# A change to a kernel

A Trainium2 kernel in raw Bass. Each change is traced through the code before it is run; then its result is given, and at the end why.

## The inputs

From the reference program:

~~~python
kernel_name = 'mk_lm_tower_d4_tok_ids512_r4_36b264'
~~~

The reference program's inputs, by name, type and shape:

~~~text
x: int32 [32, 128]
L0_tok_w: float32 [50257, 128]
L0_attn_ln1_w: float32 [4, 128]
L0_attn_ln1_b: float32 [4, 128]
L0_attn_ln2_w: float32 [4, 128]
L0_attn_ln2_b: float32 [4, 128]
L0_attn_s4_log_A_real: float32 [4, 2, 128, 32]
L0_attn_s4_A_imag: float32 [4, 2, 128, 32]
L0_attn_s4_C_re: float32 [4, 2, 128, 32]
L0_attn_s4_C_im: float32 [4, 2, 128, 32]
L0_attn_s4_log_dt: float32 [4, 2, 128]
L0_attn_s4_D: float32 [4, 2, 128]
L0_attn_s4_out_w: float32 [4, 2, 256, 128]
L0_attn_s4_out_b: float32 [4, 2, 256]
L0_attn_ff_w1: float32 [4, 1024, 128]
L0_attn_ff_b1: float32 [4, 1024]
L0_attn_ff_w2: float32 [4, 128, 512]
L0_attn_ff_b2: float32 [4, 128]
L0_ffn_ln1_g: float32 [128]
L0_ffn_ln1_b: float32 [128]
L0_ffn_wq: float32 [128, 128]
L0_ffn_wk: float32 [128, 128]
L0_ffn_wv: float32 [128, 128]
L0_ffn_wo: float32 [128, 128]
L0_ffn_ln2_g: float32 [128]
L0_ffn_ln2_b: float32 [128]
L0_ffn_wr: float32 [128, 64]
L0_ffn_w1: float32 [64, 128, 512]
L0_ffn_b1: float32 [64, 512]
L0_ffn_w2: float32 [64, 512, 128]
L0_ffn_b2: float32 [64, 128]
L1_attn_Wqkv: float32 [384, 128]
L1_attn_gamma: float32 [384]
L1_attn_beta: float32 [384]
L1_attn_Wproj: float32 [128, 128]
L1_attn_bproj: float32 [128]
L1_ffn_ln1_g: float32 [128]
L1_ffn_ln1_b: float32 [128]
L1_ffn_Wq: float32 [128, 128]
L1_ffn_bq: float32 [128]
L1_ffn_Wk: float32 [128, 128]
L1_ffn_bk: float32 [128]
L1_ffn_Wv: float32 [128, 128]
L1_ffn_bv: float32 [128]
L1_ffn_Wo: float32 [128, 128]
L1_ffn_bo: float32 [128]
L1_ffn_gate_W: float32 [128, 8]
L1_ffn_gate_b: float32 [8]
L1_ffn_W1: float32 [8, 128, 512]
L1_ffn_b1: float32 [8, 512]
L1_ffn_W2: float32 [8, 512, 128]
L1_ffn_b2: float32 [8, 128]
L2_attn_w_qkv: float32 [128, 384]
L2_attn_b_qkv: float32 [384]
L2_attn_w_out: float32 [128, 128]
L2_attn_b_out: float32 [128]
L2_ffn_Wg: float32 [128, 8]
L2_ffn_W1: float32 [8, 128, 128]
L2_ffn_b1: float32 [8, 128]
L2_ffn_W2: float32 [8, 128, 128]
L2_ffn_b2: float32 [8, 128]
L2_ffn_gamma: float32 [8, 128]
L2_ffn_beta: float32 [8, 128]
L3_attn_wq: float32 [128, 128]
L3_attn_bq: float32 [128]
L3_attn_wk: float32 [128, 128]
L3_attn_bk: float32 [128]
L3_attn_wv: float32 [128, 128]
L3_attn_bv: float32 [128]
L3_attn_wg: float32 [128, 128]
L3_attn_bg: float32 [128]
L3_ffn_gate_w: float32 [16, 128]
L3_ffn_re_w1: float32 [16, 128, 512]
L3_ffn_re_b1: float32 [16, 512]
L3_ffn_re_w2: float32 [16, 512, 128]
L3_ffn_re_b2: float32 [16, 128]
L3_ffn_se_w1: float32 [2, 128, 512]
L3_ffn_se_b1: float32 [2, 512]
L3_ffn_se_w2: float32 [2, 512, 128]
L3_ffn_se_b2: float32 [2, 128]
~~~

## The kernel

This version passes the check below. Parts that the changes do not touch are left out, as marked.

~~~python
from contextlib import ExitStack
import numpy as np
import concourse.bass as bass
from concourse import mybir
F32 = mybir.dt.float32
BF16 = mybir.dt.bfloat16
I32 = mybir.dt.int32
U32 = mybir.dt.uint32
ALU = mybir.AluOpType
ACT = mybir.ActivationFunctionType
AX_X = mybir.AxisListType.X
P = 128
B = 32
G = 4
NCH = B // G
W = G * P
EPS = 1e-5
HEADS = 8
HD = P // HEADS
DEPTH = 4
NL = 2 * DEPTH
# ... lines 22 to 36 left out
    return np.stack([cos, sin_nyq, sin, cos_nyq, inv_cos, inv_sin], axis=1).astype(np.float32)
COS, SIN_NYQ, SIN, COS_NYQ, INV_COS, INV_SIN = range(6)
class Core:
    def __init__(self, nc, ctx, ins):
        self.nc, self.ins = nc, ins
        sb = lambda name, shape, dt=F32: ctx.enter_context(nc.sbuf_tensor(name, shape, dt))
        self.h = sb("h", [P, B, P])
# ... lines 44 to 57 stand in the diff
    def __enter__(self):
        self.ctx.__enter__()
        return self
    def __exit__(self, *a):
        if self.sems and a[0] is None:
# ... lines 63 to 65 left out
    def sb(self, name, shape, dt=F32):
        return self.ctx.enter_context(self.nc.sbuf_tensor(f"{self.name}_{name}", shape, dt))
    def ps(self, name, shape, dt=F32):
        return self.ctx.enter_context(self.nc.psum_tensor(f"{self.name}_{name}", shape, dt))
    def sem(self, name):
        self.sems.append(self.nc.alloc_semaphore(f"{self.name}_{name}"))
        return self.sems[-1]
def chunk(t, c):
    return t[:, bass.ds(c * G, G), :]
# ... lines 75 to 77 left out
    nc, ins = core.nc, core.ins
# ... lines 79 to 82 left out
            def _(sp):
                with nc.allow_non_contiguous_dma("token ids, one column per sequence"):
                    sp.dma_start(ids[:, :], ins["x"].rearrange("b s -> s b")).then_inc(ids_in, 16)
                sp.dma_start(core.ident[:, :], ins["ident"]).then_inc(const_in, 16)
                sp.wait_ge(const_in, 16)
                sp.wait_ge(ids_in, 16)
            @block.gpsimd
            def _(pool):
                nc.gpsimd.memset(core.zero[:, :], 0.0)
                nc.gpsimd.memset(core.neg_half[:, :], -0.5).then_inc(const_set, 1)
                pool.wait_ge(const_set, 1)
def stage_norm(core, name, src=None, dst=None, rows=None):
    src, dst = src or core.h, dst or core.x
    nc = core.nc
    with Stage(core, name) as st:
# ... lines 98 to 100 left out
        stats_done, var_done, rstd_done, rows_in, centred = (st.sem(n) for n in (
# ... lines 102 to 105 left out
                def _(sp):
                    for k, row in enumerate(rows):
                        sp.dma_start(gain_bias[:, k, :], core.ins[row].partition_broadcast(P)).then_inc(rows_in, 16)
# ... lines 109 to 138 left out
            def _(pool):
                pool.wait_ge(var_done, 1)
                nc.gpsimd.tensor_tensor(rs[:, :], ve[:, :], core.neg_half[:, :], ALU.pow).then_inc(rstd_done, 1)
def s4_kernels(core, kf, ids):
    nc, ins = core.nc, core.ins
    N = NL * NS
    with Stage(core, "s4k") as st:
# ... lines 146 to 169 left out
        ps_t = st.ps("ps_t", [P, NL, P])
        ps_f = st.ps("ps_f", [P, 3, 512])
        raw_in, arg_done, trig_done, chain = (st.sem(n) for n in (
# ... lines 173 to 209 left out
            def _(act):
                act.wait_ge(arg_done, 1)
                nc.scalar.activation(flat(trig[:, :, :]), flat(red[:, :, :]), ACT.Sin).then_inc(trig_done, 1)
# ... lines 213 to 215 left out
                def then(*made):
                    made[-1].then_inc(chain, 1)
                    steps[0] += 1
                    dve.wait_ge(chain, steps[0])
# ... lines 220 to 379 left out
    def __init__(self, core, st, name=""):
        self.nc, self.core = core.nc, core
        self.stats = st.sb(name + "stats", [P, 2, G, 6])
        self.mv = st.sb(name + "mv", [P, 2, G, 2])
        self.ve, self.rs = st.sb(name + "ve", [P, 2, G]), st.sb(name + "rs", [P, 2, G])
        self.turn = st.sb(name + "turn", [P, 1])
        self.stats_done, self.var_done, self.rstd_done, self.centred = (
            st.sem(name + n) for n in ("stats_done", "var_done", "rstd_done", "centred"))
    def statistics(self, dve, x, n, k, free=True):
# ... lines 389 to 399 left out
    def rstd(self, pool, n, k):
        pool.wait_ge(self.var_done, n + 1)
        self.nc.gpsimd.tensor_tensor(self.rs[:, k, :], self.ve[:, k, :], self.core.neg_half[:, 0:G],
                                     ALU.pow).then_inc(self.rstd_done, 1)
# ... lines 404 to 435 left out
    nc, ins = core.nc, core.ins
# ... lines 437 to 462 left out
            def _(dve):
                dve.wait_ge(weights_in, 16 * (8 + DEPTH))
                nc.vector.tensor_scalar(out_w[:, :, 0:P], out_w[:, :, 0:P], 0.5, None, ALU.mult).then_inc(halved, 1)
                nc.vector.tensor_scalar(out_b[:, :, 0:P], out_b[:, :, 0:P], 0.5, None, ALU.mult).then_inc(halved, 1)
                dve.wait_ge(halved, 2)
        ps_a, ps_t, ps_o = st.ps("ps_a", [P, 2, 2, 512]), st.ps("ps_t", [P, 2, 512]), st.ps("ps_o", [P, 2, 512])
# ... lines 469 to 473 left out
            def _(sp):
                for d in range(DEPTH):
                    ff.load(sp, d)
            @block.tensor
            def _(pe):
                for d in range(DEPTH):
                    s4.tensor(pe, d)
                    ff.tensor(pe, d)
            @block.scalar
            def _(act):
                for d in range(DEPTH):
                    s4.scalar(act, d)
                    ff.scalar(act, d)
            @block.gpsimd
            def _(pool):
                for d in range(DEPTH):
                    s4.gpsimd(pool, d)
                    ff.gpsimd(pool, d)
            @block.vector
            def _(dve):
                for d in range(DEPTH):
                    s4.vector(dve, d)
                    ff.vector(dve, d)
                dve.wait_ge(ff.res_done, NCH * DEPTH)
S4_STEPS = 2 * NCH
def late(i, n, before=0):
    return not isinstance(i, int) or before + i >= n
class S4Pair:
    def __init__(self, core, st, u, dft, kf, out_w, out_b, norm_rows, ps_ri, ps_y, ps_z):
        self.nc, self.core, self.u, self.dft, self.kf = core.nc, core, u, dft, kf
        self.out_w, self.out_b, self.norm_rows = out_w, out_b, norm_rows
        self.ps_ri, self.ps_y, self.ps_z = ps_ri, ps_y, ps_z
        self.norm = Norm(core, st, "s4")
# ... lines 507 to 548 left out
        layer = (i & (S4_STEPS - 1)) // NCH + 2 * d
# ... lines 550 to 569 left out
    def statistics(self, dve, d, i):
        if d:
            dve.wait_ge(self.ff.res_done, NCH * (d - 1) + i + 1)
        self.norm.statistics(dve, chunk(self.core.x, i), NCH * d + i, i % 2)
# ... lines 574 to 585 left out
        layer = (i & (S4_STEPS - 1)) // NCH + 2 * d
# ... lines 587 to 596 left out
        layer = (i & (S4_STEPS - 1)) // NCH + 2 * d
# ... lines 598 to 606 left out
        N = S4_STEPS
# ... lines 608 to 633 left out
        nc, base, norm = self.nc, S4_STEPS * d, self.norm
# ... lines 635 to 674 left out
        self.nc, self.core, self.u, self.norm_cols, self.b1, self.b2 = core.nc, core, u, norm_cols, b1, b2
        self.ps_u, self.ps_t, self.ps_o = ps_u, ps_t, ps_o
        self.norm = Norm(core, st, "ff")
# ... lines 678 to 693 left out
        nc, core, base = self.nc, self.core, NCH * d
# ... lines 695 to 709 left out
    def statistics(self, dve, d, i):
        dve.wait_ge(self.xadd_done, NCH * d + i + 1)
        self.norm.statistics(dve, chunk(self.core.x, i), NCH * d + i, i % 2)
# ... lines 713 to 718 left out
        nc, core, base = self.nc, self.core, NCH * d
# ... lines 720 to 824 left out
class Attention:
    def __init__(self, core, name, src, wq, wk, wv, softmax, scale, wo=None, bq=None, bk=None, bv=None, bo=None,
                 affine=None, wg=None, bg=None, dst=None, sums=None, norm=None):
        self.norm_to, self.norm_rows = norm or (None, ())
        self.dst, self.sums = dst, sums
        self.core, self.name, self.src = core, name, src
# ... lines 831 to 834 left out
    def run(self):
        core, nc, ins = self.core, self.core.nc, self.core.ins
        softmax, src = self.softmax, self.src
        NU = 2 * B
        with Stage(core, self.name) as st:
# ... lines 840 to 846 left out
            rows = st.sb("rows", [P, 3, P])
# ... lines 848 to 875 left out
            with nc.Block() as block:
# ... lines 877 to 936 left out
                        pe.wait_ge(sem["exp"], n + 1)
# ... lines 938 to 1035 left out
                                             scale=self.att_scale).then_inc(sem["exp"], 1)
# ... lines 1037 to 1076 left out
                        pool.wait_ge(sem["exp"], n + 1)
# ... lines 1078 to 1108 left out
                def _(dve):
# ... lines 1110 to 1114 left out
                    def copy_v(c):
# ... lines 1116 to 1118 left out
                        to = v[:, c % 2, :, :, 0:HD]
# ... lines 1120 to 1138 left out
                            dve.wait_ge(sem["exp"], n - 1)
# ... lines 1140 to 1154 left out
                    def normalise(b):
                        c, g = b // G, b % G
                        dve.wait_ge(sem["pv"], 2 * b + 2)
                        got = ps_o[:, b % 2, 0:HEADS * values].rearrange("p (h e) -> p h e", e=values)
                        to = (o[:, c % 2, g, :] if self.dst is None else self.dst[:, b, :]).rearrange("p (h e) -> p h e", e=HD)
# ... lines 1160 to 1179 left out
                    def statistics(c):
                        dve.wait_ge(sem["out"], c + 1 if self.wo else G * (c + 1))
                        norm.statistics(dve, chunk(stream, c), c, c % 2)
                    def scale(c):
                        to = chunk(self.norm_to, c)
# ... lines 1185 to 1232 left out
BS = 256
BT = BS // P
C_L0 = 2 * (B * P * 2 // 64)
# ... lines 1236 to 1241 stand in the diff
    with Stage(core, name) as st:
        ps = st.ps("ps", [P, 2, 512])
        turned, copied = st.sem("turned"), st.sem("copied")
        with nc.Block() as block:
            @block.tensor
            def _(pe):
                for c in range(NCH):
                    if c >= 2:
                        pe.wait_ge(copied, c - 1)
                    for g in range(G):
                        last = nc.tensor.transpose(ps[:, c % 2, P * g:P * g + P], src[:, G * c + g, :], core.ident[:, :])
                    last.then_inc(turned, 1)
            @block.scalar
            def _(act):
                for c in range(NCH):
                    act.wait_ge(turned, c + 1)
# ... lines 1258 to 1268 stand in the diff
                scatter=True):
    nc, ins, E, K = core.nc, core.ins, r.experts, r.k
    cols = B * E
    nbank = -(-cols // 512)
    width = min(cols, 512)
    with Stage(core, name) as st:
        w = st.sb("w", [P, E])
        bias = st.sb("bias", [P, 1, E])
        iota = st.sb("iota", [P, 1, P])
        tri, tri_bf = st.sb("tri", [P, P]), st.sb("tri_bf", [P, P], BF16)
        ones_bf = st.sb("ones_bf", [P, P], BF16)
        lg, pr = st.sb("lg", [P, B, E]), st.sb("pr", [P, B, E])
        mx, z, rz = (st.sb(n, [P, B]) for n in ("mx", "z", "rz"))
        top, idx = st.sb("top", [P, B, 8]), st.sb("idx", [P, B, 8], U32)
# ... lines 1283 to 1286 left out
        pos, picked = st.sb("pos", [P, B, E]), st.sb("picked", [P, B, E])
        posk, slot = st.sb("posk", [P, B, K]), st.sb("slot", [P, B, K])
        drop, spare = st.sb("drop", [P, B, K]), st.sb("spare", [P, B, K])
# ... lines 1290 to 1304 stand in the diff
            @block.tensor
            def _(pe):
                pe.wait_ge(sem["in"], 16 * loads)
                per = width // E
# ... lines 1309 to 1311 left out
                last.then_inc(sem["mm"], 1)
                pe.wait_ge(sem["counted"], 1)
# ... lines 1314 to 1318 left out
                nc.tensor.matmul(ps_l[:, 0, 0:E], ones_bf[:, :], cum[:, B, :], start=True, stop=True).then_inc(sem["pos"], 1)
            @block.scalar
            def _(act):
                if over == "probs":
                    act.wait_ge(sem["sub"], 1)
                    nc.scalar.activation(flat(pr[:, :, :]), flat(lg[:, :, :]), ACT.Exp).then_inc(sem["exp"], 1)
# ... lines 1325 to 1330 stand in the diff
                def then(*i):
                    i[-1].then_inc(sem["chain"], 1)
                    made[0] += 1
                    dve.wait_ge(sem["chain"], made[0])
                tt, ts = nc.vector.tensor_tensor, nc.vector.tensor_scalar
                per_tile = lambda a: a[:, :].unsqueeze(2).broadcast_to((P, B, E))
# ... lines 1337 to 1342 stand in the diff
                    then(tt(lg[:, :, :], got, bias[:, :, :].broadcast_to((P, B, E)), ALU.add))
                else:
                    then(nc.vector.tensor_copy(lg[:, :, :], got))
                if over == "probs":
                    then(nc.vector.tensor_reduce(mx[:, :], lg[:, :, :], AX_X, ALU.max))
                    tt(lg[:, :, :], lg[:, :, :], per_tile(mx), ALU.subtract).then_inc(sem["sub"], 1)
                    dve.wait_ge(sem["exp"], 1)
# ... lines 1350 to 1367 left out
                           ALU.subtract).then_inc(sem["keyed"], 1)
                        dve.wait_ge(sem["keyed_exp"], 1)
# ... lines 1370 to 1387 left out
                        tt(cum[:, b + 1, :], cum[:, b, :], cnt[:, b, :], ALU.add).then_inc(sem["counted"], 1)
                    else:
                        then(tt(cum[:, b + 1, :], cum[:, b, :], cnt[:, b, :], ALU.add))
                dve.wait_ge(sem["pos"], 1)
# ... lines 1392 to 1407 left out
                else:
                    then(nc.vector.tensor_copy(pos[:, :, :], before))
                for k in range(K):
# ... lines 1411 to 1424 stand in the diff
                    then(nc.vector.tensor_copy(r.to[:, :, :], slot[:, :, :]))
# ... lines 1426 to 1444 stand in the diff
    if turns:
        with eng.Fori(0, turns) as turn:
# ... lines 1447 to 1450 left out
RING = 6
def stage_experts(core, name, r, blocks, packed, rows_in, func, grouped, norm=False):
    nc, ins = core.nc, core.ins
# ... lines 1454 to 1460 stand in the diff
        n_rows = 3 if norm else 1
        rows = st.sb("rows", [P, RING, n_rows, P])
        xt, mid = st.sb("xt", [P, 2, BS]), st.sb("mid", [P, 2, M, BS])
        yout = st.sb("yout", [P, RING, BT, P])
# ... lines 1465 to 1469 left out
        ps_t, ps_o = st.ps("ps_t", [P, 2, 512]), st.ps("ps_o", [P, 2, 512])
        ps_u = st.ps("ps_u", [P, 2, 2, 512])
        loaded = [st.sem(f"loaded{k}") for k in range(RING)]
        stored = [st.sem(f"stored{k}") for k in range(RING)]
        x_tr, x_t, up, acted, down, y_done, var_done, rstd_done = (st.sem(n) for n in (
            "x_tr", "x_t", "up", "acted", "down", "y_done", "var_done", "rstd_done"))
# ... lines 1476 to 1483 stand in the diff
            @block.sync
            def _(sp):
                def load(g, k):
                    if late(g, RING):
                        sp.wait_ge(y_done, g - RING + 1)
# ... lines 1489 to 1501 left out
            def _(pe):
                def turn(g, k):
                    pe.wait_ge(loaded[k], 16 * per * (g // RING + 1))
# ... lines 1505 to 1511 stand in the diff
                    if late(g, 2):
# ... lines 1513 to 1541 left out
            def _(act):
# ... lines 1543 to 1561 left out
                ring(act, RING, N - 1, RING, body)
# ... lines 1563 to 1572 stand in the diff
                        nc.vector.tensor_tensor(yout[:, k, :, :], got, row(0), ALU.add).then_inc(y_done, 1)
# ... lines 1574 to 1577 left out
                    nc.vector.tensor_tensor(raw[:, j, :, :], got, row(0), ALU.add).then_inc(raw_done, 1)
                    dve.wait_ge(raw_done, g + 1)
                    for t in range(BT):
                        last = nc.vector.bn_stats(stats[:, j, t, :], raw[:, j, t, :])
                    last.then_inc(stats_done, 1)
                    dve.wait_ge(stats_done, g + 1)
# ... lines 1584 to 1586 left out
                    last.then_inc(aggr_done, 1)
                    dve.wait_ge(aggr_done, g + 1)
                    nc.vector.tensor_scalar(ve[:, j, :], mv[:, j, :, 1], EPS, None, ALU.add).then_inc(var_done, 1)
# ... lines 1590 to 1596 stand in the diff
                                                              scalar=mv[:, j, t, 0:1], in1=rows[:, k, 1, :],
                                                              op0=ALU.subtract, op1=ALU.mult)
                    last.then_inc(centred, 1)
                    dve.wait_ge(centred, g + 1)
# ... lines 1601 to 1613 left out
                if norm:
                    normalise(N - 1, (N - 1) % RING)
            @block.gpsimd
# ... lines 1617 to 1623 stand in the diff
                                            ALU.pow).then_inc(rstd_done, 1)
# ... lines 1625 to 1636 left out
                ring(pool, RING, N, RING, body)
# ... lines 1638 to 1673 stand in the diff
                if add is not None:
                    for c in range(NCH):
                        nc.vector.tensor_tensor(chunk(core.h, c), chunk(core.h, c), chunk(add, c), ALU.add).then_inc(added, 1)
# ... lines 1677 to 1695 stand in the diff
                    dve.wait_ge(normed, NCH)
def stage_twice_normed(core, name, xn):
    nc = core.nc
    with Stage(core, name) as st:
        first, second = Norm(core, st, "first"), Norm(core, st, "second")
        added, normed, twice = st.sem("added"), st.sem("normed"), st.sem("twice")
        with nc.Block() as block:
# ... lines 1703 to 1716 left out
            def _(dve):
                for c in range(NCH + 3):
# ... lines 1719 to 1723 left out
                    if 1 <= c <= NCH:
                        first.scale(dve, chunk(core.x, c - 1), chunk(core.h, c - 1), c - 1, (c - 1) % 2).then_inc(normed, 1)
# ... lines 1726 to 1729 left out
def stage_l0_ffn(core):
    nc, ins = core.nc, core.ins
    with Stage(core, "l0f") as st:
        xn = st.sb("xn", [P, B, P])
# ... lines 1734 to 1746 stand in the diff
        t = st.sb("t", [P, B, P])
# ... lines 1748 to 1770 stand in the diff
    with Stage(core, name) as st:
        w1s, w2s = st.sb("w1", [P, S, M * P]), st.sb("w2", [P, S, M, P])
        b1s, b2s = st.sb("b1", [P, S, M]), st.sb("b2", [P, S, P])
# ... lines 1774 to 1785 stand in the diff
                sp.dma_start(w2s[:, :, :, :], w2.rearrange("s (m p) d -> p s m d", p=P)).then_inc(loaded, 16)
                sp.dma_start(b1s[:, :, :], b1.rearrange("s p m -> p s m")).then_inc(loaded, 16)
                sp.dma_start(b2s[:, :, :], b2.partition_broadcast(P)).then_inc(loaded, 16)
                sp.wait_ge(loaded, 64)
# ... lines 1790 to 1814 left out
            @block.scalar
# ... lines 1816 to 1821 stand in the diff
                        if m == 0 and n >= 2:
                            act.wait_ge(down, n - 1)
                        nc.scalar.activation(mid[:, n % 2, m, :], ps_u[:, q % 4, :], ACT.Gelu,
                                             bias=b1s[:, n % S, m:m + 1]).then_inc(acted, 1)
            @block.vector
            def _(dve):
# ... lines 1828 to 1831 left out
                nc.vector.tensor_scalar(b2s[:, 0, :], b2s[:, 0, :], 1.0 / S, None, ALU.mult).then_inc(scaled, 1)
                dve.wait_ge(scaled, 2)
                for c in range(NCH):
                    last = tt(chunk(core.h, c), chunk(core.h, c), b2s[:, 0:1, :].broadcast_to((P, G, P)), ALU.add)
# ... lines 1836 to 1841 stand in the diff
                        dve.wait_ge(added, n)
                    nc.vector.scalar_tensor_tensor(out=chunk(core.h, c), in0=bank4(ps_o[:, n % 2, :]), scalar=1.0 / S,
                                                   in1=chunk(core.h, c), op0=ALU.mult, op1=ALU.add).then_inc(added, 1)
                dve.wait_ge(added, S * N)
# ... lines 1846 to 1852 stand in the diff
            stage_route(core, "l3f_rt", r, xt, core.x, ins["L3_ffn_gate_wT"], gate="softmax", scatter=False)
# ... lines 1854 to 1860 stand in the diff
    nc, ins = core.nc, core.ins
    T = B * P
    with Stage(core, "l1a") as st:
        spikes = st.sb("spikes", [P, 3, T], BF16)
        tie_up = st.sb("tie_up", [P, 1])
        with Stage(core, "l1p") as s1:
# ... lines 1867 to 1874 left out
            ps_t, ps_m = s1.ps("ps_t", [P, 2, 512]), s1.ps("ps_m", [P, 2, 3, 512])
# ... lines 1876 to 1879 left out
                def _(sp):
                    sp.dma_start(w[:, :], ins["L1_attn_WqkvT"]).then_inc(sem["in"], 16)
                    with nc.allow_non_contiguous_dma("one value per feature"):
                        for k, n in enumerate(("L1_attn_gamma", "L1_attn_beta")):
                            sp.dma_start(gamma_beta[:, k, :], ins[n].rearrange("(m p) -> p m", p=P)).then_inc(sem["in"], 16)
                    sp.wait_ge(sem["in"], 48)
# ... lines 1886 to 1904 left out
                        last.then_inc(sem["mm"], 1)
# ... lines 1906 to 1928 left out
                def _(pool):
                    pool.wait_ge(sem["var"], 1)
                    nc.gpsimd.tensor_tensor(rs[:, :], ve[:, :], core.neg_half[:, 0:3], ALU.pow).then_inc(sem["rstd"], 1)
# ... lines 1932 to 1944 left out
                        dve.wait_ge(sem["mm"], c + 1)
# ... lines 1946 to 1954 left out
                    dve.wait_ge(sem["rstd"], 1)
# ... lines 1956 to 1989 left out
                def _(sp):
                    sp.dma_start(wp[:, :], ins["L1_attn_WprojT"]).then_inc(sem["in"], 16)
                    sp.dma_start(bias[:, :, :], ins["L1_attn_bproj"].unsqueeze(0).partition_broadcast(P)).then_inc(sem["in"], 16)
                    sp.dma_start(head_mask[:, :], ins["head_mask"]).then_inc(sem["in"], 16)
                    sp.wait_ge(sem["in"], 48)
# ... lines 1995 to 2058 left out
                        last.then_inc(sem["mm"], 1)
# ... lines 2060 to 2096 left out
                                act.wait_ge(sem["mm"], c - 2)
                            nc.scalar.copy(ot[:, (c - 1) % 2, :], ps_m[:, 0, :]).then_inc(sem["ot"], 1)
                    act.wait_ge(sem["o_tr"], NCH)
                    act.wait_ge(sem["mm"], NCH - 2)
# ... lines 2101 to 2126 left out
                        dve.wait_ge(sem["mm"], c + 1)
# ... lines 2128 to 2130 left out
                    def statistics(c):
                        dve.wait_ge(sem["out"], c + 1)
                        norm.statistics(dve, chunk(core.h, c), c, c % 2)
# ... lines 2134 to 2161 left out
    nc, ins = core.nc, core.ins
# ... lines 2163 to 2171 left out
                def _(dve):
                    nc.vector.memset(acc[:, :, :], 0.0)
                    nc.vector.memset(weight[:, :], 1.0).then_inc(ready, 1)
                    dve.wait_ge(ready, 1)
                    nc.vector.tensor_copy(go[:, :], weight[:, :]).then_inc(ready, 1)
                    dve.wait_ge(ready, 2)
# ... lines 2178 to 2184 left out
def l2_level_end(core, acc, z, ws, weight, go):
    nc = core.nc
    with Stage(core, "l2e") as st:
# ... lines 2188 to 2191 left out
        log_done, chain, total_done, all_done = (st.sem(n) for n in ("log_done", "chain", "total_done", "all_done"))
        with nc.Block() as block:
            @block.scalar
            def _(act):
                nc.scalar.activation(logz[:, :, :], z[:, :, :], ACT.Ln).then_inc(log_done, 1)
            @block.tensor
            def _(pe):
                pe.wait_ge(total_done, 1)
                nc.tensor.matmul(ps[:, 0:1], ones[:, :], total[:, :], start=True, stop=True).then_inc(all_done, 1)
# ... lines 2201 to 2203 left out
                def then(*i):
                    i[-1].then_inc(chain, 1)
                    made[0] += 1
                    dve.wait_ge(chain, made[0])
# ... lines 2208 to 2222 left out
def l2_out(core, acc):
    nc, ins = core.nc, core.ins
    with Stage(core, "l2o") as st:
        w, bias = st.sb("w", [P, P]), st.sb("bias", [P, 1, P])
        at = st.sb("at", [P, 2, W])
        ps_t, ps_o = st.ps("ps_t", [P, 2, 512]), st.ps("ps_o", [P, 2, 512])
        loaded, turned, copied, mm, biased, added = (st.sem(n) for n in ("loaded", "turned", "copied", "mm", "biased", "added"))
        norm, normed = Norm(core, st), st.sem("normed")
        with nc.Block() as block:
            @block.sync
            def _(sp):
                sp.dma_start(w[:, :], ins["L2_attn_w_out"]).then_inc(loaded, 16)
                sp.dma_start(bias[:, :, :], ins["L2_attn_b_out"].unsqueeze(0).partition_broadcast(P)).then_inc(loaded, 16)
                sp.wait_ge(loaded, 32)
# ... lines 2237 to 2257 left out
            def _(act):
                for c in range(NCH):
                    act.wait_ge(turned, c + 1)
                    if c >= 2:
                        act.wait_ge(mm, c - 1)
                    nc.scalar.copy(at[:, c % 2, :], ps_t[:, c % 2, :]).then_inc(copied, 1)
# ... lines 2264 to 2292 left out
        core = Core(nc, ctx, ins)
# ... lines 2294 to 2313 left out
def host_layout(inputs):
    a = {k: np.ascontiguousarray(v) for k, v in inputs.items()}
    out = {}
    put = lambda name, v: out.__setitem__(name, np.ascontiguousarray(v))
# ... lines 2318 to 2332 left out
    for layer, w1, b1, w2, rows in (("L0_ffn", "w1", "b1", "w2", ("b2",)), ("L1_ffn", "W1", "b1", "W2", ("b2",)),
# ... lines 2334 to 2336 left out
        E = w1.shape[0]
        w2 = w2.reshape(E, -1, P, P).transpose(0, 2, 1, 3).reshape(E, P, -1)
        put(layer + "_packed", np.concatenate([w1, w2, by_feature(b1)], axis=2))
# ... lines 2340 to 2345 stand in the diff
    for n, part in enumerate("qkv"):
# ... lines 2347 to 2357 left out
    arrays, ins = {}, {}
    for name, a in host_layout(inputs).items():
        arrays[f"in_{name}_dram"] = a
        ins[name] = nc.dram_tensor(f"in_{name}_dram", a.shape, mybir.dt.from_np(a.dtype), kind="ExternalInput").ap()
# ... lines 2362 to 2365 left out
~~~

## The check

Each version is built for the chip and then run in the instruction-level simulator with its race detector on. The run must end, and the outputs must be finite and agree with the reference within bounds. A version can fail by a data race, a semaphore race, a deadlock, NaN or inf, wrong values, a read of memory that it has not written, or a refusal by the build. The simulator fills memory that was never written with NaN and refuses most reads of bytes that still belong to an earlier tile.

## Change 1, to the kernel above

~~~diff
--- before.py
+++ after.py
@@ -44,14 +44,15 @@
         self.x = sb("x", [P, B, P])
         self.ident = sb("ident", [P, P])
         self.neg_half = sb("neg_half", [P, B])
-        self.slots_in = nc.dram_tensor("slots_in", (SLOTS, P), F32).ap()
-        self.slots_out = nc.dram_tensor("slots_out", (SLOTS, P), F32).ap()
-        self.zero = sb("zero", [P, P])
+        self.slots_in = nc.dram_tensor("slots_in", (SLOTS, P + 1), F32).ap()
+        self.returned = nc.dram_tensor("returned", (MAX_K * B * P, P), F32).ap()
+        self.zero = sb("zero", [P, P + 1])
         self.zeroed = ctx.enter_context(nc.semaphore("zeroed"))
 def start_zeroing(core, sp):
-    n = SLOTS // P
-    sp.dma_start(core.slots_in.rearrange("(p n) d -> p n d", p=P),
-                 core.zero[:, :].unsqueeze(1).broadcast_to((P, n, P))).then_inc(core.zeroed, 16)
+    for rows, width in ((core.slots_in, P + 1), (core.returned, P)):
+        n = rows.shape[0] // P
+        sp.dma_start(rows.rearrange("(p n) d -> p n d", p=P),
+                     core.zero[:, 0:width].unsqueeze(1).broadcast_to((P, n, width))).then_inc(core.zeroed, 16)
 class Stage:
     def __init__(self, core, name):
         self.nc, self.name, self.ctx, self.sems = core.nc, name, ExitStack(), []
@@ -1236,6 +1237,8 @@
 assert C_L0 == BS
 def blocks_of(experts, k):
     return (B * P * k + experts * (BS - 1)) // BS
+MAX_K = 4
+TAG = 2 * MAX_K * B * P
 SLOTS = max(64, blocks_of(8, 1), blocks_of(8, 2), blocks_of(16, 4)) * BS
 def stage_transpose(core, name, src, dst):
     nc = core.nc
@@ -1258,11 +1261,11 @@
                     nc.scalar.copy(dst[:, W * c:W * c + W], ps[:, c % 2, :]).then_inc(copied, 1)
                 act.wait_ge(copied, NCH)
 class Routing:
-    def __init__(self, core, st, experts, k):
-        self.experts, self.k = experts, k
+    def __init__(self, core, st, experts, k, layer):
+        self.experts, self.k, self.tag = experts, k, TAG * (layer + 1)
         self.gates = st.sb("gates", [P, B, k])
         self.to = st.sb("to", [P, B, k], I32)
-        self.back = st.sb("back", [P, B, k], I32)
+        self.tags = st.sb("tags", [P, B, k])
         self.blocks = blocks_of(experts, k)
         self.block_expert = st.sb("block_expert", [P, self.blocks], I32)
 def stage_route(core, name, r, xt, x_rows, gate_w, gate_b=None, over="probs", gate="share", capacity=None,
@@ -1290,15 +1293,17 @@
         nb, end, start = st.sb("nb", [P, E]), st.sb("end", [P, E]), st.sb("start", [P, 1, E])
         past, which = st.sb("past", [P, r.blocks, E]), st.sb("which", [P, r.blocks])
         ps_l, ps_p = st.ps("ps_l", [P, nbank, 512]), st.ps("ps_p", [P, nbank, 512])
-        sem = {n: st.sem(n) for n in ("in", "mm", "sub", "exp", "chain", "counted", "pos", "placed", "scattered",
-                                      "keyed", "keyed_exp")}
-        loads = 3 + (gate_b is not None)
+        sem = {n: st.sem(n) for n in ("in", "mm", "sub", "exp", "chain", "counted", "pos", "placed", "keyed",
+                                      "keyed_exp")}
+        loads = 4 + (gate_b is not None)
+        sc = Scatter(core, st, r, x_rows) if scatter else None
         with nc.Block() as block:
             @block.sync
             def _(sp):
                 sp.dma_start(w[:, :], gate_w).then_inc(sem["in"], 16)
                 sp.dma_start(iota[:, :, :], ins["iota_row"].unsqueeze(1)).then_inc(sem["in"], 16)
                 sp.dma_start(tri[:, :], ins["tri"]).then_inc(sem["in"], 16)
+                sp.dma_start(r.tags[:, :, :], ins["tags"][:, :, 0:K]).then_inc(sem["in"], 16)
                 if gate_b is not None:
                     sp.dma_start(bias[:, :, :], gate_b.unsqueeze(0).partition_broadcast(P)).then_inc(sem["in"], 16)
                 sp.wait_ge(sem["in"], 16 * loads)
@@ -1325,6 +1330,9 @@
                 if gate == "softmax":
                     act.wait_ge(sem["keyed"], 1)
                     nc.scalar.activation(flat(topk[:, :, :]), flat(topm[:, :, :]), ACT.Exp).then_inc(sem["keyed_exp"], 1)
+                if sc:
+                    for b in range(B):
+                        sc.scalar(act, b)
             @block.vector
             def _(dve):
                 made = [0]
@@ -1337,6 +1345,7 @@
                 dve.wait_ge(sem["in"], 16 * loads)
                 nc.vector.tensor_copy(tri_bf[:, :], tri[:, :])
                 nc.vector.memset(ones_bf[:, :], 1.0)
+                ts(r.tags[:, :, :], r.tags[:, :, :], -float(r.tag), None, ALU.add)
                 dve.wait_ge(sem["mm"], 1)
                 got = ps_l[:, :, 0:width].rearrange("p n (b e) -> p (n b) e", e=E)
                 if gate_b is not None:
@@ -1411,14 +1420,12 @@
                     then(tt(picked[:, :, :], pos[:, :, :], oh[:, k, :, :], ALU.mult))
                     then(nc.vector.tensor_reduce(posk[:, :, k], picked[:, :, :], AX_X, ALU.add))
                 if capacity is None:
-                    nc.vector.tensor_copy(r.to[:, :, :], posk[:, :, :])
-                    then(nc.vector.tensor_copy(r.back[:, :, :], posk[:, :, :]))
+                    then(nc.vector.tensor_copy(r.to[:, :, :], posk[:, :, :]))
                 else:
                     then(ts(drop[:, :, :], posk[:, :, :], float(capacity), None, ALU.is_ge))
                     then(ts(posk[:, :, :], posk[:, :, :], float(capacity - 1), None, ALU.min))
                     then(nc.vector.scalar_tensor_tensor(out=slot[:, :, :], in0=idxf[:, :, :], scalar=float(capacity),
                                                         in1=posk[:, :, :], op0=ALU.mult, op1=ALU.add))
-                    then(nc.vector.tensor_copy(r.back[:, :, :], slot[:, :, :]))
                     then(ts(spare[:, :, :], slot[:, :, :], float(SLOTS), None, ALU.subtract))
                     then(tt(spare[:, :, :], spare[:, :, :], drop[:, :, :], ALU.mult))
                     then(tt(slot[:, :, :], slot[:, :, :], spare[:, :, :], ALU.subtract))
@@ -1426,19 +1433,42 @@
                     then(ts(drop[:, :, :], drop[:, :, :], -1.0, 1.0, ALU.mult, ALU.add))
                     then(tt(r.gates[:, :, :], r.gates[:, :, :], drop[:, :, :], ALU.mult))
                 nc.vector.memset(mx[:, :], 0.0).then_inc(sem["placed"], 1)
+                if sc:
+                    for b in range(B):
+                        sc.vector(dve, b)
             @block.gpsimd
             def _(pool):
                 pool.wait_ge(sem["placed"], 1)
-                pool.wait_ge(core.zeroed, 16)
-                if scatter:
-                    scatter_rows(core, pool, r, x_rows, sem["scattered"])
-def scatter_rows(core, pool, r, x_rows, scattered):
-    for b in range(B):
-        for k in range(r.k):
-            core.nc.gpsimd.indirect_dma_start(core.slots_in, bass.IndirectOffsetOnAxis(r.to[:, b, k:k + 1], 0),
-                                              x_rows[:, b, :], None, bounds_check=SLOTS - 1,
-                                              oob_is_err=False).then_inc(scattered, 16)
-    pool.wait_ge(scattered, 16 * B * r.k)
+                if sc:
+                    sc.gpsimd(pool)
+class Scatter:
+    STAGED = 4
+    def __init__(self, core, st, r, x_rows):
+        self.core, self.nc, self.r, self.x_rows = core, core.nc, r, x_rows
+        self.staged = st.sb("staged", [P, self.STAGED, r.k, P + 1])
+        self.copied, self.tagged, self.wrote = (st.sem(n) for n in ("copied", "tagged", "wrote"))
+    def free(self, eng, b):
+        if b >= self.STAGED:
+            eng.wait_ge(self.wrote, 16 * self.r.k * (b - self.STAGED + 1))
+    def scalar(self, act, b):
+        K = self.r.k
+        self.free(act, b)
+        self.nc.scalar.copy(self.staged[:, b % self.STAGED, :, 0:P],
+                            self.x_rows[:, b:b + 1, :].broadcast_to((P, K, P))).then_inc(self.copied, 1)
+    def vector(self, dve, b):
+        self.free(dve, b)
+        self.nc.vector.tensor_copy(self.staged[:, b % self.STAGED, :, P], self.r.tags[:, b, :]).then_inc(self.tagged, 1)
+    def gpsimd(self, pool):
+        K = self.r.k
+        pool.wait_ge(self.core.zeroed, 32)
+        for b in range(B):
+            pool.wait_ge(self.copied, b + 1)
+            pool.wait_ge(self.tagged, b + 1)
+            for k in range(K):
+                self.nc.gpsimd.indirect_dma_start(self.core.slots_in, bass.IndirectOffsetOnAxis(self.r.to[:, b, k:k + 1], 0),
+                                                  self.staged[:, b % self.STAGED, k, :], None, bounds_check=SLOTS - 1,
+                                                  oob_is_err=False).then_inc(self.wrote, 16)
+        pool.wait_ge(self.wrote, 16 * B * K)
 def ring(eng, lo, hi, size, body):
     assert lo % size == 0
     turns = (hi - lo) // size
@@ -1454,7 +1484,8 @@
     F = 2 * P + 1
     M = packed.shape[2] // F
     with Stage(core, name) as st:
-        weights, xin = st.sb("weights", [P, RING, M * F]), st.sb("xin", [P, RING, BT, P])
+        weights, xin = st.sb("weights", [P, RING, M * F]), st.sb("xin", [P, RING, BT, P + 1])
+        back = st.sb("back", [P, RING, BT], I32)
         w1s = weights[:, :, 0:M * P]
         w2s = weights[:, :, M * P:2 * M * P].rearrange("p k (m d) -> p k m d", d=P)
         b1s = weights[:, :, 2 * M * P:M * F]
@@ -1476,8 +1507,8 @@
         raw_done, stats_done, aggr_done, centred = (st.sem(n) for n in ("raw_done", "stats_done", "aggr_done", "centred"))
         N = blocks
         per = 3
+        last_row = r.k * B * P - 1
         buf = core.slots_in.rearrange("(n p) d -> p n d", p=P)
-        out = core.slots_out.rearrange("(n p) d -> p n d", p=P)
         def late(i, n):
             return not isinstance(i, int) or i >= n
         with nc.Block() as block:
@@ -1505,7 +1536,7 @@
                     if late(g, 2):
                         pe.wait_ge(x_t, g - 1)
                     for t in range(BT):
-                        last = nc.tensor.transpose(ps_t[:, k % 2, P * t:P * t + P], xin[:, k, t, :], core.ident[:, :])
+                        last = nc.tensor.transpose(ps_t[:, k % 2, P * t:P * t + P], xin[:, k, t, 0:P], core.ident[:, :])
                     last.then_inc(x_tr, 1)
                 def first(g, k):
                     pe.wait_ge(x_t, g + 1)
@@ -1563,10 +1594,14 @@
                 activate(N - 1, (N - 1) % RING)
             @block.vector
             def _(dve):
+                def find_rows(g, k):
+                    nc.vector.tensor_scalar(back[:, k, :], xin[:, k, :, P], float(r.tag), None, ALU.add)
                 def output(g, k):
                     dve.wait_ge(down, g + 1)
                     if not norm and late(g, RING):
-                        dve.wait_ge(stored[k], 16 * (g // RING))
+                        dve.wait_ge(stored[k], 16 * BT * (g // RING))
+                    if not norm:
+                        find_rows(g, k)
                     got = ps_o[:, k % 2, 0:BS].rearrange("p (t d) -> p t d", d=P)
                     row = lambda n: rows[:, k, n:n + 1, :].broadcast_to((P, BT, P))
                     if not norm:
@@ -1590,7 +1625,8 @@
                 def normalise(g, k):
                     j = k % 2
                     if late(g, RING):
-                        dve.wait_ge(stored[k], 16 * (g // RING))
+                        dve.wait_ge(stored[k], 16 * BT * (g // RING))
+                    find_rows(g, k)
                     dve.wait_ge(rstd_done, g + 1)
                     for t in range(BT):
                         last = nc.vector.scalar_tensor_tensor(out=raw[:, j, t, :], in0=raw[:, j, t, :],
@@ -1617,7 +1653,11 @@
             def _(pool):
                 def store(g, k):
                     pool.wait_ge(y_done, g + 1)
-                    pool.dma_start(out[:, bass.ds(g * BT, BT), :], yout[:, k, :, :]).then_inc(stored[k], 16)
+                    for t in range(BT):
+                        nc.gpsimd.indirect_dma_start(core.returned[0:last_row + 1, :],
+                                                     bass.IndirectOffsetOnAxis(back[:, k, t:t + 1], 0),
+                                                     yout[:, k, t, :], None, bounds_check=last_row,
+                                                     oob_is_err=False).then_inc(stored[k], 16)
                 def rstd(g, k):
                     pool.wait_ge(var_done, g + 1)
                     nc.gpsimd.tensor_tensor(rs[:, k % 2, :], ve[:, k % 2, :], core.neg_half[:, 0:BT],
@@ -1638,36 +1678,36 @@
                 if norm:
                     store(N - 1, (N - 1) % RING)
                 for k in range(RING):
-                    pool.wait_ge(stored[k], 16 * ((N - k + RING - 1) // RING))
-def stage_combine(core, name, r, blocks, add=None, out=None):
+                    pool.wait_ge(stored[k], 16 * BT * ((N - k + RING - 1) // RING))
+def stage_combine(core, name, r, add=None, out=None):
     nc, K = core.nc, r.k
     per = G * K
     with Stage(core, name) as st:
-        R = 8
-        y = st.sb("y", [P, R, P])
+        R = 4
+        y = st.sb("y", [P, R, K, G, P])
         got = [st.sem(f"got{k}") for k in range(R)]
         added, used, normed, stored = (st.sem(n) for n in ("added", "used", "normed", "stored"))
         norm = Norm(core, st) if out is None else None
         with nc.Block() as block:
+            @block.sync
+            def _(sp):
+                for c in range(NCH):
+                    if c >= R:
+                        sp.wait_ge(used, per * (c - R + 1))
+                    for k in range(K):
+                        rows = core.returned[(k * NCH + c) * W:(k * NCH + c) * W + W, :]
+                        sp.dma_start(y[:, c % R, k, :, :], rows.rearrange("(g p) d -> p g d", p=P)).then_inc(got[c % R], 16)
             if out is not None:
-                @block.sync
-                def _(sp):
+                @block.scalar
+                def _(act):
                     for c in range(NCH):
-                        sp.wait_ge(used, per * (c + 1))
-                        sp.dma_start(out[G * c:G * c + G].rearrange("b s d -> s b d"), chunk(core.h, c)).then_inc(stored, 16)
-                    sp.wait_ge(stored, 16 * NCH)
-            @block.gpsimd
-            def _(pool):
-                for n in range(B * K):
-                    if n >= R:
-                        pool.wait_ge(used, n - R + 1)
-                    nc.gpsimd.indirect_dma_start(y[:, n % R, :], None, core.slots_out[0:blocks * BS, :],
-                                                 bass.IndirectOffsetOnAxis(r.back[:, n // K, n % K:n % K + 1], 0)
-                                                 ).then_inc(got[n % R], 16)
-                    if norm and n >= per + R and (n - R) % per == 0:
-                        norm.rstd(pool, (n - R) // per - 1, ((n - R) // per - 1) % 2)
-                if norm:
-                    for c in range((B * K - 1 - R) // per, NCH):
+                        act.wait_ge(used, per * (c + 1))
+                        act.dma_start(out[G * c:G * c + G].rearrange("b s d -> s b d"), chunk(core.h, c)).then_inc(stored, 16)
+                    act.wait_ge(stored, 16 * NCH)
+            if norm:
+                @block.gpsimd
+                def _(pool):
+                    for c in range(NCH):
                         norm.rstd(pool, c, c % 2)
             @block.vector
             def _(dve):
@@ -1677,19 +1717,21 @@
                     dve.wait_ge(added, NCH)
                 def scale(c):
                     norm.scale(dve, chunk(core.x, c), chunk(core.h, c), c, c % 2).then_inc(normed, 1)
-                for n in range(B * K):
-                    b, k = n // K, n % K
-                    dve.wait_ge(got[n % R], 16 * (n // R + 1))
-                    if k:
-                        dve.wait_ge(used, n)
-                    nc.vector.scalar_tensor_tensor(out=core.h[:, b, :], in0=y[:, n % R, :], scalar=r.gates[:, b, k:k + 1],
-                                                   in1=core.h[:, b, :], op0=ALU.mult, op1=ALU.add).then_inc(used, 1)
-                    if norm and (n + 1) % per == 0:
-                        c = n // per
-                        dve.wait_ge(used, n + 1)
-                        norm.statistics(dve, chunk(core.h, c), c, c % 2)
+                for c in range(NCH):
+                    dve.wait_ge(got[c % R], 16 * K * (c // R + 1))
+                    for k in range(K):
+                        if k:
+                            dve.wait_ge(used, per * c + G * k)
+                        for g in range(G):
+                            b = G * c + g
+                            nc.vector.scalar_tensor_tensor(out=core.h[:, b, :], in0=y[:, c % R, k, g, :],
+                                                           scalar=r.gates[:, b, k:k + 1], in1=core.h[:, b, :],
+                                                           op0=ALU.mult, op1=ALU.add).then_inc(used, 1)
+                    if norm:
                         if c:
                             scale(c - 1)
+                        dve.wait_ge(used, per * (c + 1))
+                        norm.statistics(dve, chunk(core.h, c), c, c % 2)
                 dve.wait_ge(used, B * K)
                 if norm:
                     scale(NCH - 1)
@@ -1734,13 +1776,13 @@
         stage_twice_normed(core, "l0f_ln", xn)
         Attention(core, "l0f_att", xn, "L0_ffn_wq", "L0_ffn_wk", "L0_ffn_wv", True, HD ** -0.5, wo="L0_ffn_wo",
                   affine=("L0_ffn_ln1_g", "L0_ffn_ln1_b"), norm=(xn, ("L0_ffn_ln2_g", "L0_ffn_ln2_b"))).run()
-        r = Routing(core, st, 64, 2)
+        r = Routing(core, st, 64, 2, 0)
         with Stage(core, "l0f_xt") as st2:
             xt = st2.sb("xt", [P, B * P])
             stage_transpose(core, "l0f_tr", xn, xt)
             stage_route(core, "l0f_rt", r, xt, xn, ins["L0_ffn_wr"], capacity=C_L0)
         stage_experts(core, "l0f_ex", r, 64, ins["L0_ffn_packed"], ins["L0_ffn_rows"], ACT.Gelu_apprx_tanh, False)
-        stage_combine(core, "l0f_co", r, 64, add=core.x)
+        stage_combine(core, "l0f_co", r, add=core.x)
 def stage_l1_ffn(core):
     nc, ins = core.nc, core.ins
     with Stage(core, "l1f") as st:
@@ -1748,23 +1790,23 @@
         Attention(core, "l1f_att", core.x, "L1_ffn_Wq", "L1_ffn_Wk", "L1_ffn_Wv", True, HD ** -0.5, wo="L1_ffn_Wo",
                   bq="L1_ffn_bq", bk="L1_ffn_bk", bv="L1_ffn_bv", bo="L1_ffn_bo",
                   norm=(t, ("L1_ffn_ln1_g", "L1_ffn_ln1_b"))).run()
-        r = Routing(core, st, 8, 1)
+        r = Routing(core, st, 8, 1, 1)
         with Stage(core, "l1f_xt") as st2:
             xt = st2.sb("xt", [P, B * P])
             stage_transpose(core, "l1f_tr", t, xt)
             stage_route(core, "l1f_rt", r, xt, t, ins["L1_ffn_gate_W"], ins["L1_ffn_gate_b"], gate="value")
         stage_experts(core, "l1f_ex", r, r.blocks, ins["L1_ffn_packed"], ins["L1_ffn_rows"], ACT.Gelu_apprx_tanh, True)
-        stage_combine(core, "l1f_co", r, r.blocks)
+        stage_combine(core, "l1f_co", r)
 def stage_l2_ffn(core):
     nc, ins = core.nc, core.ins
     with Stage(core, "l2f") as st:
-        r = Routing(core, st, 8, 2)
+        r = Routing(core, st, 8, 2, 2)
         with Stage(core, "l2f_xt") as st2:
             xt = st2.sb("xt", [P, B * P])
             stage_transpose(core, "l2f_tr", core.x, xt)
             stage_route(core, "l2f_rt", r, xt, core.x, ins["L2_ffn_Wg"], over="logits", gate="softmax")
         stage_experts(core, "l2f_ex", r, r.blocks, ins["L2_ffn_packed"], ins["L2_ffn_rows"], ACT.Relu, True, norm=True)
-        stage_combine(core, "l2f_co", r, r.blocks)
+        stage_combine(core, "l2f_co", r)
 def stage_shared(core, name, r, xt, w1, b1, w2, b2, experts):
     nc, ins, S = core.nc, core.ins, experts
     M = w1.shape[2] // P
@@ -1774,12 +1816,12 @@
         mid = st.sb("mid", [P, 2, M, W])
         ps_u, ps_o = st.ps("ps_u", [P, 4, 512]), st.ps("ps_o", [P, 2, 512])
         loaded, up, acted, down, added, scaled = (st.sem(n) for n in ("loaded", "up", "acted", "down", "added", "scaled"))
-        scattered = st.sem("scattered")
+        sc = Scatter(core, st, r, core.x)
         N = NCH
         with nc.Block() as block:
             @block.gpsimd
             def _(pool):
-                scatter_rows(core, pool, r, core.x, scattered)
+                sc.gpsimd(pool)
             @block.sync
             def _(sp):
                 sp.dma_start(w1s[:, :, :], w1.rearrange("s p f -> p s f")).then_inc(loaded, 16)
@@ -1816,6 +1858,8 @@
             def _(act):
                 act.wait_ge(loaded, 64)
                 for n in range(S * N):
+                    for b in range(B * n // (S * N), B * (n + 1) // (S * N)):
+                        sc.scalar(act, b)
                     for m in range(M):
                         q = M * n + m
                         act.wait_ge(up, q + 1)
@@ -1836,6 +1880,8 @@
                 last.then_inc(scaled, 1)
                 dve.wait_ge(scaled, 3)
                 for n in range(S * N):
+                    for b in range(B * n // (S * N), B * (n + 1) // (S * N)):
+                        sc.vector(dve, b)
                     c = n // S
                     dve.wait_ge(down, n + 1)
                     if n:
@@ -1846,7 +1892,7 @@
 def stage_l3_ffn(core, out):
     nc, ins = core.nc, core.ins
     with Stage(core, "l3f") as st:
-        r = Routing(core, st, 16, 4)
+        r = Routing(core, st, 16, 4, 3)
         with Stage(core, "l3f_xt") as st2:
             xt = st2.sb("xt", [P, B * P])
             stage_transpose(core, "l3f_tr", core.x, xt)
@@ -1854,7 +1900,7 @@
             stage_shared(core, "l3f_sh", r, xt, ins["L3_ffn_se_w1"], ins["L3_ffn_se_b1"], ins["L3_ffn_se_w2"],
                          ins["L3_ffn_se_b2"], 2)
         stage_experts(core, "l3f_ex", r, r.blocks, ins["L3_ffn_packed"], ins["L3_ffn_rows"], ACT.Gelu, True)
-        stage_combine(core, "l3f_co", r, r.blocks, out=out)
+        stage_combine(core, "l3f_co", r, out=out)
 MAGIC = float(1.5 * 2 ** 23)
 TIE_UP = float(2.0 ** -22)
 def stage_l1_attn(core):
@@ -2340,6 +2386,8 @@
         put(layer + "_rows", np.stack([a[f"{layer}_{n}"] for n in rows], axis=1))
     put("L3_ffn_gate_wT", a["L3_ffn_gate_w"].T)
     put("iota_row", np.broadcast_to(np.arange(P, dtype=np.float32), (P, P)))
+    token = np.arange(B)[None, :, None] * P + np.arange(P)[:, None, None]
+    put("tags", (token + np.arange(MAX_K) * B * P).astype(np.float32))
     put("tri", np.triu(np.ones((P, P), np.float32), 1))
     put("L1_attn_WqkvT", a["L1_attn_Wqkv"].T)
     put("L1_attn_WprojT", a["L1_attn_Wproj"].T)
~~~

### Trace

**Step 1. Inventory, in diff order.**
- `Core`: `slots_in` rows grow to 129 floats, `slots_out` becomes `returned` (MAX_K*B*P rows of 128), and `zero` becomes [P, 129]. `start_zeroing` issues two DMAs on `zeroed`.
- Constants: `MAX_K`, `TAG`. `Routing` gains `tag` and `tags`, and loses `back`.
- `stage_route`: a fourth load (`tags`), a `Scatter` object, an in-place subtract of the tag, `back` writes removed, ACT and DVE loops added.
- `Scatter`: buffer `staged` with 4 slots, semaphores `copied`, `tagged`, `wrote`.
- `stage_experts`: `xin` rows of 129, `back` [P, 6, 2], `find_rows`, two indirect stores per block on `stored[k]`.
- `stage_combine`: plain loads of `y` by sync, `R = 4`, output DMAs moved to ACT, DVE loop regrouped.
- Callers pass a layer. `stage_shared` interleaves `Scatter`. Host adds `tags`.

**Step 2. Shapes and zeroing.** `blocks_of(16, 4)` = (16384 + 4080)//256 = 79, so SLOTS = 20224 and n = 158. `returned` has 16384 rows, n = 128. Sources are `zero[:, 0:129]` and `zero[:, 0:128]`, and the memset covers `core.zero[:, :]`. Both DMAs add 16, and the pool waits `zeroed, 32`, the full total, so all zeros have landed.

**Step 3. Tag arithmetic: can a stale row be stored?** Host tags are token + k*4096, from 0 to 16383, with shape (128, 32, 4). Layer 0 writes t - 32768, layer 1 t - 65536, layer 3 t - 131072. `find_rows` adds the current tag. A zero row in layer 0 gives 32768, past `last_row` 8191. A layer-0 row read in layer 1 gives 32768 + t, past 4095. A layer-2 row read in layer 3 gives 32768 + t, past 16383. All are skipped by `bounds_check=last_row`, and all are exact in fp32. Live rows have unique targets.

**Step 4. Dropped tokens.** Their slot is SLOTS, skipped by `bounds_check=SLOTS - 1`. Nothing stores their row in `returned`, but it was zeroed, and their gate is zeroed too, so combine adds 0.

**Step 5. The tags load.** For K = 1, `ins["tags"][:, :, 0:K]` is runs of one float with step 4 between them. The last dimension is still unit step. Whether the builder wants `allow_non_contiguous_dma` here is not visible. `loads` becomes 4 or 5, matching the DMAs. The DVE subtract follows `dve.wait_ge(sem["in"], 16 * loads)`, and many `then` waits separate it from the reads in `sc.vector`.

**Step 6. Scatter, first trips.** With K = 2: ACT copies b = 0..3 with no wait, and DVE tags b = 0..3 with no wait. The pool waits `copied, b + 1` and `tagged, b + 1`, then issues K indirect DMAs, each `.then_inc(self.wrote, 16)`. Nothing between b = 0 and b = 3 makes the pool wait on `wrote`, so eight DMAs can be in flight on one semaphore, able to add 128 altogether.

**Step 7. Scatter at b = 4.** `eng.wait_ge(self.wrote, 16 * self.r.k * (b - self.STAGED + 1))` is a wait for 32, after which ACT and DVE overwrite `staged[:, 0]`. Does 32 mean that b = 0's two DMAs have landed? The Trainium skill, in "DMA: Bandwidth & Descriptors", says a DMA's 16 increments come from engines finishing independently, and that two DMAs in flight sharing one semaphore can fill each other's count. Engines ahead may have posted for b = 1, 2 and 3 while one engine has still to read its share of b = 0. For instance 15 engines with three posts each give 45 ≥ 32, with the sixteenth at zero. The wait then passes early. No other line orders the overwrite: `copied` and `tagged` go the other way, and the only full wait is the pool's last one.

**Step 8. Middle and last trips.** At b = 16, K = 4, the wait is 64 * 13 = 832, while the pool may have issued up to b = 15, which is 1024. The same mixture can meet it. At b = 31 the wait is 1792 with up to 1984 issued. The final `16 * B * K` is the whole count and is sound. The old `scatter_rows` had only that full wait and read `x_rows` directly, so this partial wait is new. `loaded[k]` and `stored[k]`, by contrast, have one semaphore per ring slot.

**Step 9. Expert ring.** Does `stored[k]` have the same trouble, having two DMAs per block? Block g = 6, k = 0 waits 32 * 1. The third and fourth DMAs on `stored[0]` need `y_done` of block 6, which follows this wait. Only full totals are awaited. The closing wait for N = 79, k = 0 is 32 * 14, equal to blocks 0, 6, ..., 78. Sound.

**Step 10. `find_rows` neighbours.** It reads `xin` after `down` (or later in `normalise`), and `down` follows the transpose that waited `loaded[k]`. The refill waits `y_done, g - RING + 1`, and the `y_done` instruction comes after `find_rows` in DVE's strict FIFO. The pool reads `back` after `y_done, g + 1`. `back` is rewritten only after the `stored[k]` wait. This holds.

**Step 11. Combine.** Row (k*8 + c)*512 + g*128 + p equals k*4096 + (4c + g)*128 + p, the tag. `got[c % 4]` takes K DMAs and is awaited at 16*K*(c//4 + 1); the reload at c = 4 waits `used, per * 1`, after DVE consumed slot 0. Waits `per * c + G * k` order the sums in `h`. `scale(c - 1)` precedes `statistics(c)`, so slots c % 2 of `ve` and `rs` are free. The output DMAs wait `per * (c + 1)`.

**Step 12. Deadlock in `stage_shared`.** There are 16 trips with 2 values of b each. At n = 2, ACT needs `wrote` for b = 0, whose tag DVE wrote at n = 0. At trip n, ACT depends on DVE's trip n - 2 tags, which need `down` n - 2, coming from earlier ACT work. No cycle. `core.x` is not written there in printed lines, and `staged` costs 4*4*129*4 = 8256 bytes; the stage total is partly unseen.

**Step 13. Weighing.** Tags, expert ring, combine and interleaving close. What remains is `wrote`: a threshold below the outstanding total, reachable by increments of different DMAs, guarding reuse of `staged`. It exists already in the first routed layer at b = 4. Values may come out right on a given schedule, and a data-race report over `staged` is the second candidate, but the wait itself is the ambiguous object, so the forecast is a semaphore race.

Verdict before the run: it fails with a semaphore race (chance of passing: 21 in 100).

### Result

The version was refused by the build.

~~~text
ValueError: Your last dimension for in_tags_dram ap.ap=[[4, 4096]] isn't contiguous! This results in O(n) DMAs for 1 element each. Fix or silence with `dma_start(..., allow_slow_non_contiguous=True)` or `with nc.allow_non_contiguous_dma(reason=...)`, which add [1, 1] padding
  line 2348, in tower: stage_l1_ffn(core)
  line 1797, in stage_l1_ffn: stage_route(core, "l1f_rt", r, xt, t, ins["L1_ffn_gate_W"], ins["L1_ffn_gate_b"], gate="value")
  line 1301, in stage_route: @block.sync
  line 1306, in _: sp.dma_start(r.tags[:, :, :], ins["tags"][:, :, 0:K]).then_inc(sem["in"], 16)
~~~

## Trying a fix

The build refuses the tags load in `stage_route` when called by `stage_l1_ffn`, whose `Routing(core, st, 8, 1, 1)` sets K = 1. Change 1 stores `tags` on the host as [128, 32, 4], with the choice index last. `ins["tags"][:, :, 0:K]` then takes one float out of every four: 128 * 32 = 4096 elements at step 4, which is the message's `[[4, 4096]]`. Layer 0 passed this line because K = 2 leaves runs of two floats. A repair can supply a slice with a contiguous last dimension for every K. Putting the choice index before the sequence index on the host, in `r.tags` and at both uses gives runs of at least 32 floats and keeps the tile's size. No other printed DMA of the change takes single elements from such rows.

~~~diff
--- before.py
+++ after.py
@@ -1266,5 +1266,5 @@
         self.gates = st.sb("gates", [P, B, k])
         self.to = st.sb("to", [P, B, k], I32)
-        self.tags = st.sb("tags", [P, B, k])
+        self.tags = st.sb("tags", [P, k, B])
         self.blocks = blocks_of(experts, k)
         self.block_expert = st.sb("block_expert", [P, self.blocks], I32)
@@ -1304,5 +1304,5 @@
                 sp.dma_start(iota[:, :, :], ins["iota_row"].unsqueeze(1)).then_inc(sem["in"], 16)
                 sp.dma_start(tri[:, :], ins["tri"]).then_inc(sem["in"], 16)
-                sp.dma_start(r.tags[:, :, :], ins["tags"][:, :, 0:K]).then_inc(sem["in"], 16)
+                sp.dma_start(r.tags[:, :, :], ins["tags"][:, 0:K, :]).then_inc(sem["in"], 16)
                 if gate_b is not None:
                     sp.dma_start(bias[:, :, :], gate_b.unsqueeze(0).partition_broadcast(P)).then_inc(sem["in"], 16)
@@ -1458,5 +1458,5 @@
     def vector(self, dve, b):
         self.free(dve, b)
-        self.nc.vector.tensor_copy(self.staged[:, b % self.STAGED, :, P], self.r.tags[:, b, :]).then_inc(self.tagged, 1)
+        self.nc.vector.tensor_copy(self.staged[:, b % self.STAGED, :, P], self.r.tags[:, :, b]).then_inc(self.tagged, 1)
     def gpsimd(self, pool):
         K = self.r.k
@@ -2387,6 +2387,6 @@
     put("L3_ffn_gate_wT", a["L3_ffn_gate_w"].T)
     put("iota_row", np.broadcast_to(np.arange(P, dtype=np.float32), (P, P)))
-    token = np.arange(B)[None, :, None] * P + np.arange(P)[:, None, None]
-    put("tags", (token + np.arange(MAX_K) * B * P).astype(np.float32))
+    token = np.arange(B)[None, None, :] * P + np.arange(P)[:, None, None]
+    put("tags", (token + np.arange(MAX_K)[None, :, None] * B * P).astype(np.float32))
     put("tri", np.triu(np.ones((P, P), np.float32), 1))
     put("L1_attn_WqkvT", a["L1_attn_Wqkv"].T)
~~~

The load now ends in 32 adjacent floats for K = 1, 2 and 4, and each tag still equals token + k * 4096, so this refusal goes. SBUF use and the count of four or five loads stay the same. The build stopped before the simulator ran, so the shared `wrote` semaphore is untested: at b = 4 the wait for 32 can be met by increments of later DMAs. That second fault makes a semaphore race the likely outcome. Chance of passing: 14 in 100.

The patched version failed with a semaphore race.

~~~text
SemaphoreRace: DVE (I-10287) waits for semaphore $113 l0f_rt_wrote >= 32, which can be met by Pool (I-10350) (incremented it to 16), Pool (I-10353) (incremented it to 32) and also by Pool (I-10374) (incremented it to 112), Pool (I-10377) (incremented it to 128): on hardware the wait may pass after either.
~~~

### A second try, on top of the first

The first try's cause was right: its refusal is gone, and a fault that it hid now shows, the one Step 7 found. The new message says DVE waits for `l0f_rt_wrote` >= 32. With K = 2 that means b = 0's two DMAs, which count to 16 and 32. The DMAs counting to 112 and 128 belong to b = 3; they carry no wait on `wrote` before them, so their increments can fill the count while b = 0 is still read. A repair can keep increments of other slots out of the count that frees a slot. One semaphore per slot of `staged` does that. Use b of slot s needs 16 * K * (b // STAGED), and b's own DMAs wait for `copied` and `tagged`, so they come after both freeing waits. The closing wait must then cover every slot. `got[c % R]` and `stored[k]` are already per slot.

~~~diff
--- before.py
+++ after.py
@@ -1447,8 +1447,9 @@
         self.core, self.nc, self.r, self.x_rows = core, core.nc, r, x_rows
         self.staged = st.sb("staged", [P, self.STAGED, r.k, P + 1])
-        self.copied, self.tagged, self.wrote = (st.sem(n) for n in ("copied", "tagged", "wrote"))
+        self.copied, self.tagged = st.sem("copied"), st.sem("tagged")
+        self.wrote = [st.sem(f"wrote{s}") for s in range(self.STAGED)]
     def free(self, eng, b):
         if b >= self.STAGED:
-            eng.wait_ge(self.wrote, 16 * self.r.k * (b - self.STAGED + 1))
+            eng.wait_ge(self.wrote[b % self.STAGED], 16 * self.r.k * (b // self.STAGED))
     def scalar(self, act, b):
         K = self.r.k
@@ -1468,6 +1469,7 @@
                 self.nc.gpsimd.indirect_dma_start(self.core.slots_in, bass.IndirectOffsetOnAxis(self.r.to[:, b, k:k + 1], 0),
                                                   self.staged[:, b % self.STAGED, k, :], None, bounds_check=SLOTS - 1,
-                                                  oob_is_err=False).then_inc(self.wrote, 16)
-        pool.wait_ge(self.wrote, 16 * B * K)
+                                                  oob_is_err=False).then_inc(self.wrote[b % self.STAGED], 16)
+        for s in range(self.STAGED):
+            pool.wait_ge(self.wrote[s], 16 * K * (B // self.STAGED))
 def ring(eng, lo, hi, size, body):
     assert lo % size == 0
~~~

Each slot's wait now asks for everything issued on its semaphore, and the next DMAs there follow the ACT and DVE waits. For K = 2 the closing total is 16 * 2 * 8 = 256 per slot, for K = 4 it is 512, and B = 32 divides evenly by 4. Three more semaphores per `Scatter` are needed, with no more SBUF. The remaining risk lies in the later stages that no run has reached, chiefly the indirect stores and the regrouped combine. Chance of passing: 66 in 100.

The patched version passed the check.

The pass confirms the two patches together: the contiguous tags load and one `wrote` semaphore per slot of `staged`, under the simulator's schedule and race detector; the patched version was not run on a chip. Both faults are cured without extra order: four slots can still be in flight, and every part of the change stays. The layout patch was also run without the semaphore patch, and there the refusal alone was gone.

## Why change 1 failed

The first rule comes from the message: in a raw Bass kernel like this one, a DMA whose last dimension is not contiguous is refused unless it is explicitly permitted. In a DRAM slice such as this one, a dimension of count 1 drops out before that test. Before the change there was no tags load, and the positions were computed on VectorE.

The second rule decides the wait in `free`. An increment that a wait did not count is safe when it is ordered after the wait, or after the increments that the wait counted. The DMAs of b = 1 to 3 were ordered after neither: the pool issues them without waiting on `wrote` or for the freeing waits of b = 4, and nothing orders DMAs across engines. The Trainium skill, in "DMA: Bandwidth & Descriptors", gives the remedy: one semaphore for each slot in flight. Before the change `scatter_rows` read `x_rows` directly and waited only for the full total, so no partial count guarded a reused buffer.

On a chip. The build refuses this version, so no program exists and nothing reaches a chip.

The trace in hindsight. Step 5 stood on the right line with the right numbers: K = 1, single floats, 4 apart. It then claimed "The last dimension is still unit step" without dropping the count-1 dimension, and left the builder's demand as "not visible". The kept code showed that demand: the token id load is wrapped in `nc.allow_non_contiguous_dma("token ids, one column per sequence")` and the gamma and beta loads in `"one value per feature"`, while the new load has no wrapper. Step 13 then counted the tags as closed and forecast a semaphore race, although a refusal by the build comes before any run.

The suspicion in steps 6 to 8 about the single `wrote` was right. Once the load was mended, the run failed on the very wait that Step 7 named, at b = 4 with K = 2, and the patched version passed with a semaphore for each slot. Step 9, which cleared `stored[k]`, and Step 11, on combine, hold as well.

To carry over. When a new DMA slices the last dimension of a DRAM array by a parameter, work out the access pattern for every caller's value, dropping a dimension of count 1. If the remaining last step is not 1, look for the `allow_non_contiguous_dma` wrapper that similar loads in the kernel carry. A build refusal can hide a race behind it, so keep a suspicion about a shared DMA semaphore open until a run reaches it.
